# A change to a kernel

A Trainium2 kernel in raw Bass for eight cores. Each change is traced through the code before it is run; then its result is given, and at the end why.

## The reference

~~~python
import numpy as np
import jax
import jax.numpy as jnp
def _softmax(x, axis=-1):
    return jax.nn.softmax(x, axis=axis)
def _gelu(x):
    return jax.nn.gelu(x, approximate=True)
def _silu(x):
    return jax.nn.silu(x)
def _sigmoid(x):
    return jax.nn.sigmoid(x)
def _layernorm(x, axis=-1, eps=1e-05):
    m = jnp.mean(x, axis=axis, keepdims=True)
    v = jnp.var(x, axis=axis, keepdims=True)
    return (x - m) / jnp.sqrt(v + eps)
def _scatter_add(tgt, idx, src, axis=0):
    return tgt.at[idx].add(src)
def _segment_sum(src, seg, n):
    return jax.ops.segment_sum(src, seg, n)
kernel_name = 'mk_rec_standalone_d1_rec_r8_0b0195'
def setup_inputs(seed: int=0):
    np.random.seed(seed)
    _w = jnp.asarray
    def _rec_inputs():
        import jax
        import jax.numpy as jnp
        _rk = jax.random.key(seed)
        r_inputs = -0.000849101 + 1.0004 * jax.random.normal(jax.random.fold_in(_rk, 1), (512, 39, 16), jnp.float32)
        return r_inputs
    r_inputs = _rec_inputs()
    def _L0_rec_setup():
        import jax, jax.numpy as jnp
        import numpy as np
        B, F0, D = (256, 39, 16)
        CROSS = [128, 128, 128]
        key = jax.random.key(seed)
        k0, k1, k2, k3 = jax.random.split(key, 4)
        inputs = jax.random.normal(k0, (B, F0, D), dtype=jnp.float32)
        f0 = jax.random.normal(k1, (F0 * F0, CROSS[0]), dtype=jnp.float32) * 0.05
        f1 = jax.random.normal(k2, (CROSS[0] * F0, CROSS[1]), dtype=jnp.float32) * 0.05
        f2 = jax.random.normal(k3, (CROSS[1] * F0, CROSS[2]), dtype=jnp.float32) * 0.05
        return {'inputs': inputs, 'f0': f0, 'f1': f1, 'f2': f2}
    _L0_rec_all = _L0_rec_setup()
    _L0_rec_in = {k: v for k, v in _L0_rec_all.items() if k in ('f0', 'f1', 'f2')}
    del _L0_rec_all
    return {'r_inputs': r_inputs, 'L0_rec_f0': _L0_rec_in['f0'], 'L0_rec_f1': _L0_rec_in['f1'], 'L0_rec_f2': _L0_rec_in['f2']}
def reference(r_inputs, L0_rec_f0, L0_rec_f1, L0_rec_f2):
    import jax
    import jax.numpy as jnp
    def _L0_rec_ref(inputs, f0, f1, f2):
        import jax, jax.numpy as jnp
        import numpy as np
        B, F0, D = (256, 39, 16)
        CROSS = [128, 128, 128]
        filters = [f0, f1, f2]
        x0 = inputs
        xk = inputs
        outs = []
        for W in filters:
            b, f, d = x0.shape
            g = xk.shape[1]
            z = jnp.einsum('bfd,bgd->bfgd', x0, xk).reshape(b, f * g, d)
            cur = jnp.einsum('bpd,pm->bmd', z, W)
            outs.append(cur)
            xk = cur
        result = jnp.concatenate(outs, axis=1)
        return jnp.sum(result, axis=-1)
    y = _L0_rec_ref(r_inputs, L0_rec_f0, L0_rec_f1, L0_rec_f2)
    return y
_drawn_inputs = setup_inputs
def setup_inputs(seed=0):
    import zlib
    import numpy as np
    out = dict(_drawn_inputs(seed))
    spreads = {}
    factors = {}
    for name, (base, spread) in spreads.items():
        noise = np.random.default_rng([zlib.crc32(name.encode()), seed]).standard_normal(out[name].shape)
        drawn = base * np.exp(spread * noise) if base else spread * noise
        out[name] = jnp.asarray(drawn.astype(out[name].dtype))
    for name, factor in factors.items():
        out[name] = (out[name] * factor).astype(out[name].dtype)
    return out
~~~

## The kernel

This version passes the check below. Lines that stand in the diff are not repeated here, as marked.

~~~python
from contextlib import ExitStack
import concourse.bass as bass
from concourse import mybir
ALU = mybir.AluOpType
ACT = mybir.ActivationFunctionType
F32 = mybir.dt.float32
F32R = mybir.dt.float32r
BF16 = mybir.dt.bfloat16
AX_X = mybir.AxisListType.X
NCORES = 8
BATCH, F, D, M = 512, 39, 16, 128
B = BATCH // NCORES
N = B * D
P = 128
SHIFTS = F // 2 + 1
# ... lines 16 to 25 stand in the diff
F1 = F + 1
GF = 4
PIECES = [(f, min(GF, F - f)) for f in range(0, F, GF)]
NG = len(PIECES)
# ... lines 30 to 38 stand in the diff
S_AT = {step: k for k, step in enumerate(S_STEPS)}
V_OF = [[i for i in range(NG) if KINDS[j][i] == "v"] for j in range(TILES)]
S_OF = [[i for i in range(NG) if KINDS[j][i] == "s"] for j in range(TILES)]
# ... lines 42 to 67 stand in the diff
Y3_SUM_AT = (6, 6)
ADDS = [[(g, g - 1) for g in range(1, len(groups))] for groups in S_OF]
A_TILES = [j for j in range(TILES) if "a" in KINDS[j]]
S_MAX = [max(len(groups) for groups in S_OF[i::2]) for i in range(2)]
def added_at(j, g):
# ... lines 73 to 79 stand in the diff
        def ps(name):
# ... lines 81 to 91 stand in the diff
        x1l = sb("x1l", [P, N], F32R)
        xcol = sb("xcol", [P, TILES * F])
        acc = [sb(f"acc{i}", [P, CHAINS * M]) for i in range(2)]
        prod = [[sb(f"prod{i}_{g}", [P, GF * M]) for g in range(S_MAX[i])] for i in range(2)]
        first_group = sb("first_group", [P, GF * M])
        q = [sb(f"q{i}", [P, M]) for i in range(2)]
        x2 = [sb(f"x2{i}", [P, M]) for i in range(2)]
        xd = sb("xd", [P, TILES * BT * F1])
        S = sb("S", [P, F1, B])
        y1 = sb("y1", [P, B])
        y3s = sb("y3s", [BH, 2, M])
        zeros = sb("zeros", [P, WARM_COLS], BF16)
        table = sb("table", [1, 8], BF16)
        vbank = [ps(f"vbank{i}") for i in range(RING)]
# ... lines 106 to 118 stand in the diff
        xcol_loaded = sem("xcol_loaded")
        xd_loaded = sem("xd_loaded")
        w0sym_ready = sem("w0sym_ready")
        z_ready = sem("z_ready")
        l1_done = sem("l1_done")
        x1h_ready = sem("x1h_ready")
# ... lines 125 to 133 stand in the diff
        s_done = sem("s_done")
        first_sum_ready = sem("first_sum_ready")
        sum_ready = sem("sum_ready")
        adds_done = [sem(f"adds_done{j}") for j in range(TILES)]
        q_ready = sem("q_ready")
        x2_ready = sem("x2_ready")
        S_full = sem("S_full")
        S_stored = sem("S_stored")
        y3_full = sem("y3_full")
        y3_first = sem("y3_first")
        y3_summed = sem("y3_summed")
        y_stored = sem("y_stored")
        def cols(f, n):
            return slice(f * M, (f + n) * M)
        def S_in(j, part):
            f0, f1 = S_PARTS[j][part]
            return Sbanks[j][part][:, 0:BT * (f1 - f0)].rearrange("p (b f) -> p f b", f=f1 - f0)
# ... lines 151 to 178 stand in the diff
            sp.wait_ge(l1_free, NB)
            sp.dma_start(y12t[0:M, :], y1[:, :]).then_inc(y_stored, 16)
            sp.wait_ge(y3_summed, QUADS - 1)
            sp.dma_start(y3[0:BH, :], y3s[:, 0, :]).then_inc(y_stored, 16)
            sp.wait_ge(S_stored, TILES - 1 + len(S_PARTS[-1]))
            sp.dma_start(y12t[M:2 * M, :], S[:, F, :]).then_inc(y_stored, 16)
            sp.wait_ge(y3_summed, 2 * (QUADS - 1))
            sp.dma_start(y3[BH:B, :], y3s[:, 1, :]).then_inc(y_stored, 16)
# ... lines 187 to 203 stand in the diff
                if KINDS[j][i] == "v":
# ... lines 205 to 220 stand in the diff
                    pe.wait_ge(s_done, k - RING + 1)
                out = bank[k % RING][:, 0:n * M]
# ... lines 223 to 235 stand in the diff
                else:
                    pe.matmul(out, l, wh, start=True, stop=False)
                    pe.matmul(out, h, wh, start=False, stop=False)
                    pe.matmul(out, h, wl, start=False, stop=True).then_inc(full, 1)
            def sum_d(j):
                pe.wait_ge(x2_ready, j + 1)
# ... lines 242 to 250 stand in the diff
                              start=True, stop=True).then_inc(S_full, 1)
            def keep_warm(bank, n):
                for _ in range(n):
                    pe.matmul(bank[:, 0:WARM_COLS], zeros[:, 0:P], zeros[:, :], start=True, stop=True)
            def fields_to_y3(half):
                for part in range(len(W2_LOADS)):
                    pe.wait_ge(w2_loaded[part], 16)
                if half:
                    pe.wait_ge(y3_summed, QUADS - 1)
                for f in range(F):
                    if half == 0 and f == 0:
                        pe.wait_ge(S_stored, TILES // 2)
                    if half == 1 and f in [f0 for f0, _ in S_PARTS[-1]]:
                        pe.wait_ge(S_stored, TILES + [f0 for f0, _ in S_PARTS[-1]].index(f))
                    quad = f % QUADS
                    mm = pe.matmul(y3bank[BH * quad:BH * (quad + 1), 0:M], S[:, f, half * BH:(half + 1) * BH],
                                   w2raw[:, cols(f, 1)], start=(f < QUADS), stop=(f >= F - QUADS))
# ... lines 268 to 278 stand in the diff
                    fields_to_y3(0)
            pe.wait_ge(s_done, len(S_STEPS))
            keep_warm(sbank[0], WARM_LAST)
            sum_d(TILES - 1)
            fields_to_y3(1)
        @block.scalar
        def _(act):
            def head_w1(i):
# ... lines 287 to 296 stand in the diff
                    act.activation(S[:, f0:f1, j * BT:(j + 1) * BT], S_in(j, part), ACT.Copy).then_inc(S_stored, 1)
            def first_y3(half):
                act.wait_ge(y3_full, half + 1)
                act.activation(y3s[:, half, :], y3bank[0:BH, 0:M], ACT.Copy).then_inc(y3_first, 1)
            def wait_until_free(j, g):
                if j >= 2 and g == len(S_OF[j - 2]) - 1:
                    act.wait_ge(q_ready, j - 1)
                elif j >= 2 and g < len(S_OF[j - 2]):
                    act.wait_ge(adds_done[j - 2], added_at(j - 2, g))
            def scale(j, i):
                k = S_AT[j, i]
                f, n = PIECES[i]
                if KINDS[j][i] == "a":
                    if A_TILES.index(j):
                        act.wait_ge(first_sum_ready, A_TILES.index(j))
                    out = first_group
                else:
                    g = S_OF[j].index(i)
                    out = prod[j % 2][g]
                    wait_until_free(j, g)
                act.wait_ge(s_full, k + 1)
                for e in range(n):
# ... lines 319 to 340 stand in the diff
                    first_y3(0)
            store_S(TILES - 1)
# ... lines 343 to 373 stand in the diff
                    if quad == 1:
                        dve.wait_ge(y3_first, half + 1)
                    else:
                        dve.wait_ge(y3_summed, half * (QUADS - 1) + quad - 1)
                    dve.tensor_tensor(y3s[:, half, :], y3bank[BH * quad:BH * (quad + 1), 0:M], y3s[:, half, :],
                                      ALU.add).then_inc(y3_summed, 1)
            def scale_and_sum(j, i):
                k = V_AT[j, i]
                f, n = PIECES[i]
                if i == V_OF[j][0] and j >= 2:
                    dve.wait_ge(sum_ready, j - 1)
                if i == V_OF[j][0] and j in A_TILES:
                    dve.wait_ge(s_done, S_AT[j, KINDS[j].index("a")] + 1)
                    dve.tensor_tensor(acc[j % 2][:, :], first_group[:, 0:HALF], first_group[:, HALF:2 * HALF],
                                      ALU.add).then_inc(first_sum_ready, 1)
                dve.wait_ge(v_full, k + 1)
                for e in range(n):
                    a = acc[j % 2][:, e % CHAINS * M:(e % CHAINS + 1) * M]
                    x = xcol[:, j * F + f + e:j * F + f + e + 1]
                    src = vbank[k % RING][:, e * M:(e + 1) * M]
                    if i == V_OF[j][0] and e < CHAINS and j not in A_TILES:
                        op = dve.tensor_scalar(a, src, x, None, ALU.mult)
                    else:
                        if i == V_OF[j][0] and e < CHAINS:
                            dve.wait_ge(first_sum_ready, A_TILES.index(j) + 1)
                        else:
                            dve.wait_ge(v_ops, V_OPS[k] + e + 1 - CHAINS)
                        op = dve.scalar_tensor_tensor(a, src, x, a, ALU.mult, ALU.add)
                    op.then_inc(v_ops, 1)
            def fold(j):
                dve.wait_ge(v_ops, V_OPS[V_AT[j, V_OF[j][-1]] + 1])
                if j >= 2:
                    dve.wait_ge(S_full, j - 1)
                dve.tensor_tensor(x2[j % 2][:, :], acc[j % 2][:, 0:M], acc[j % 2][:, M:2 * M],
                                  ALU.add).then_inc(sum_ready, 1)
            def finish_x2(j):
# ... lines 410 to 434 stand in the diff
                    sum_y1(Y1_AT[j, i])
                for tile in FOLD_AT.get((j, i), []):
                    fold(tile)
                for tile in FINISH_AT.get((j, i), []):
                    finish_x2(tile)
                if (j, i) == Y3_SUM_AT:
                    sum_y3(0)
            fold(TILES - 1)
            finish_x2(TILES - 1)
# ... lines 444 to 458 stand in the diff
                if k:
                    pool.wait_ge(adds_done[j], k)
                p, o = prod[j % 2][into], prod[j % 2][other]
                pool.tensor_tensor(p[:, :], o[:, :], p[:, :], ALU.add).then_inc(adds_done[j], 1)
            def fold(j):
                adds = ADDS[j]
                p = prod[j % 2][adds[-1][0]]
                pool.wait_ge(adds_done[j], len(adds))
                pool.tensor_tensor(p[:, 0:HALF], p[:, 0:HALF], p[:, HALF:2 * HALF], ALU.add).then_inc(adds_done[j], 1)
                if j >= 2:
                    pool.wait_ge(x2_ready, j - 1)
# ... lines 470 to 492 stand in the diff
    from concourse.bass_utils import run_bass_kernel_spmd
    x_all = np.asarray(r_inputs)
    f0 = np.asarray(L0_rec_f0).reshape(F, F, M)
    w0 = np.zeros((2, PT * SPT, F, M), f0.dtype)
    fs = np.arange(F)
    for s in range(SHIFTS):
        w0[0, s] = f0[fs, (fs + s) % F]
# ... lines 500 to 528 stand in the diff
        out.append(np.concatenate([res["y12t"].T, res["y3"]], axis=1))
    return np.ascontiguousarray(np.concatenate(out, axis=0))
~~~

## The check

Each version is built for the chip and then run in the instruction-level simulator with its race detector on. The run must end, and the outputs must be finite and agree with the reference within bounds. A version can fail by a data race, a semaphore race, a deadlock, NaN or inf, wrong values, a read of memory that it has not written, or a refusal by the build. The simulator fills memory that was never written with NaN and refuses most reads of bytes that still belong to an earlier tile.

## Change 1, to the kernel above

~~~diff
--- before.py
+++ after.py
@@ -16,10 +16,14 @@
 SPT = P // F
 ROWS = SPT * F
 PT = -(-SHIFTS // SPT)
-BLOCKS = [(0, 128), (128, 128), (256, 256), (512, 512)]
-NB = len(BLOCKS)
-X_CUT = 4
-W0_PARTS = [(0, 2), (2, 4), (4, 6), (6, 7)]
+BW = N // 2
+NB = N // BW
+HEADS = 4
+HW = N // HEADS
+REST_ROW = 64
+ROWS_HL = REST_ROW + F
+SEL = F + SPT * PT - 1
+W0_PARTS = [(0, 1), (1, 3), (3, 5), (5, 7)]
 TILE = 128
 TILES = N // TILE
 BT = TILE // D
@@ -30,9 +34,8 @@
 HALF = GF * M // 2
 S_PARTS = [[(0, F1)]] * (TILES - 1) + [[(0, 8), (8, F1)]]
 CHAINS = 2
-KINDS = ["svsvsvsvsv"] * 2 + ["asvsvsvssv", "svsvsvsvsv", "asvsvsvsvv", "asvsvsvssv", "asvsvsvsvv", "assvsvsvvv"]
-STEPS = [(j, i - j) for i in range(NG + 1) for j in (0, 1) if 0 <= i - j < NG]
-STEPS += [(j, i) for j in range(2, TILES) for i in range(NG)]
+KINDS = ["svsvsvsvsv", "svsvsvsvvv"] * 3 + ["svsvsvsvsv", "ssvsvsvvvv"]
+STEPS = [(j, i) for j in range(TILES) for i in range(NG)]
 V_STEPS = [(j, i) for j, i in STEPS if KINDS[j][i] == "v"]
 S_STEPS = [(j, i) for j, i in STEPS if KINDS[j][i] != "v"]
 V_AT = {step: k for k, step in enumerate(V_STEPS)}
@@ -42,26 +45,20 @@
 V_OPS = [sum(PIECES[i][1] for _, i in V_STEPS[:k]) for k in range(len(V_STEPS) + 1)]
 RING = 3
 W2_LOADS = [(i, min(i + 2, NG)) for i in range(0, NG, 2)]
-X_C_BEFORE = 8
 WARM, WARM_LAST, WARM_COLS = 40, 40, 128
-L1_AFTER = {2: 0, 3: 2}
-L1_AT = {(0, 0): (1, 0, PT), (1, 6): (2, 0, PT), (2, 3): (3, 0, 1), (2, 5): (3, 1, 2), (2, 7): (3, 2, 3), (2, 8): (3, 3, 4),
-         (2, 9): (3, 4, 5), (3, 1): (3, 5, 6), (3, 2): (3, 6, 7)}
-Z_AT = {(1, 3): (2, 0, 3), (0, 5): (2, 3, 7), (1, 9): (3, 0, 1), (2, 1): (3, 1, 2), (2, 3): (3, 2, 4), (2, 5): (3, 4, 5),
-        (2, 7): (3, 5, 6), (2, 9): (3, 6, 7)}
-Y1_AT = {(0, 1): 0, (1, 1): 1, (1, 7): 2, (3, 5): 3}
-X1H_AT = {(1, 6): 2, (3, 3): 3}
-X1L_AT = {(1, 7): 2, (3, 4): 3}
-W1H_AT = {(0, 0): [4], (1, 0): [6], (0, 2): [7], (1, 2): [8], (0, 4): [9]}
-W1H_BY_POOL = 5
-W1H_BY_ACT = [i for i in range(NG) if i != W1H_BY_POOL]
-W1L_BY_POOL = [3, 6, 7, 9]
-W1L_BY_DVE = [i for i in range(NG) if i not in W1L_BY_POOL]
-W1L_AT = {(0, 1): 4, (1, 1): 5, (0, 5): 8}
-SUM_AT = {(3, 0): 0, (4, 2): 1, (4, 7): 2, (5, 3): 3, (6, 3): 4, (7, 2): 5, (7, 9): 6}
-STORE_AT = {(3, 6): 0, (4, 4): 1, (4, 8): 2, (5, 6): 3, (6, 6): 4, (7, 3): 5, (7, 9): 6}
-FOLD_AT = {(1, 9): [0, 1], (3, 1): [2], (4, 3): [3], (5, 1): [4], (6, 1): [5], (7, 2): [6]}
-FINISH_AT = {(2, 7): [0], (3, 3): [1], (3, 9): [2], (4, 7): [3], (5, 7): [4], (6, 7): [5], (7, 4): [6]}
+SHIFTED = [(0, -1), (0, 0), (0, 1), (1, -1)] + [(0, t) for t in range(2, PT)] + [(1, t) for t in range(PT)]
+SHIFT_AT = {item: u for u, item in enumerate(SHIFTED)}
+AHEAD = 5
+SEL_BY_DVE = [-1, 0]
+SEL_BY_POOL = [(1, 4), (4, PT)]
+X1L_AT = {(1, 1): 1}
+Y1_AT = {(2, 1): 1}
+SUM_AT = {(2, 0): 0, (3, 0): 1, (4, 0): 2, (5, 0): 3, (6, 0): 4, (7, 0): 5, (7, 9): 6}
+STORE_AT = {(2, 4): 0, (3, 4): 1, (4, 4): 2, (5, 4): 3, (6, 4): 4, (7, 3): 5, (7, 9): 6}
+FOLD_AT = {(j + 1, 1): [j] for j in range(TILES - 2)}
+FOLD_AT[7, 2] = [6]
+FINISH_AT = {(j + 1, 7): [j] for j in range(TILES - 2)}
+FINISH_AT[7, 4] = [6]
 QUADS = 4
 BH = B // 2
 Y3_AT = (6, 2)
@@ -73,7 +70,7 @@
     return max(k + 1 for k, add in enumerate(ADDS[j]) if g in add)
 def rows_of(t):
     return F * min(SPT, SHIFTS - SPT * t)
-def cin(nc, xblocks, xcols, xdiag, w0, w1, w2, y12t, y3):
+def cin(nc, xrows, selects, xcols, xdiag, w0, w1, w2, y12t, y3):
     with ExitStack() as ctx:
         def sb(name, shape, dt=F32):
             return ctx.enter_context(nc.sbuf_tensor(name, shape, dt))
@@ -81,11 +78,16 @@
             return ctx.enter_context(nc.psum_tensor(name, [P, GF * M], F32))
         def sem(name):
             return ctx.enter_context(nc.semaphore(name))
-        xrep = [sb(f"xrep{k}", [ROWS, PT + 1, w]) for k, (_, w) in enumerate(BLOCKS)]
-        w0pair = sb("w0pair", [ROWS, PT, 2, M])
+        xrow = sb("xrow", [F, N])
+        xhl = sb("xhl", [ROWS_HL, N], F32R)
+        selraw = sb("selraw", [ROWS_HL, SEL])
+        sel = sb("sel", [ROWS_HL, PT + 1, ROWS], F32R)
+        base = sb("base", [ROWS, N])
+        z = sb("z", [ROWS, PT, N])
+        w0pair = sb("w0pair", [P, PT, 2, M])
         w0sym = sb("w0sym", [ROWS, PT, M])
-        staging = sb("staging", [P, F * M])
-        w1raw, w2raw = staging, staging
+        w1raw = sb("w1raw", [P, F * M])
+        w2raw = sb("w2raw", [P, F * M])
         w1h = sb("w1h", [P, F * M], F32R)
         w1l = sb("w1l", [P, F * M], F32R)
         x1h = sb("x1h", [P, N], F32R)
@@ -106,13 +108,21 @@
         sbank = [ps(f"sbank{i}") for i in range(RING)]
         l1bank = ps("l1bank")
         Sbank = ps("Sbank")
-        Sbanks = [[l1bank if j in (1, 3) else Sbank, sbank[1]] for j in range(TILES)]
+        Sbanks = [[l1bank if j in (0, 2) else Sbank, sbank[1]] for j in range(TILES)]
         y3bank = l1bank
-        l1out = [bank[:, 0:w] for bank, (_, w) in zip((l1bank, Sbank, l1bank, l1bank), BLOCKS)]
+        l1out = [l1bank[:, :], Sbank[:, :]]
+        shift_banks = [vbank[0], sbank[0], vbank[1], sbank[1], vbank[2], sbank[2]]
         zeros_ready = sem("zeros_ready")
         table_ready = sem("table_ready")
-        xa_loaded = [sem(f"xa_loaded{i}") for i in range(2)]
-        x_loaded = [sem(f"x_loaded{k}") for k in range(NB)]
+        x_loaded = sem("x_loaded")
+        sel_loaded = sem("sel_loaded")
+        gap_ready = sem("gap_ready")
+        head_ready = sem("head_ready")
+        rest_ready = sem("rest_ready")
+        sel_dve_ready = sem("sel_dve_ready")
+        sel_pool_ready = sem("sel_pool_ready")
+        shift_full = sem("shift_full")
+        base_ready = sem("base_ready")
         w0_loaded = [sem(f"w0_loaded{i}") for i in range(len(W0_PARTS))]
         w1_loaded = [sem(f"w1_loaded{i}") for i in range(NG)]
         w2_loaded = [sem(f"w2_loaded{i}") for i in range(len(W2_LOADS))]
@@ -125,9 +135,7 @@
         x1l_ready = sem("x1l_ready")
         l1_free = sem("l1_free")
         w1h_ready = sem("w1h_ready")
-        w1h_pool_ready = sem("w1h_pool_ready")
-        w1l_dve_ready = sem("w1l_dve_ready")
-        w1l_pool_ready = sem("w1l_pool_ready")
+        w1l_ready = sem("w1l_ready")
         v_full = sem("v_full")
         v_ops = sem("v_ops")
         s_full = sem("s_full")
@@ -151,28 +159,29 @@
         def load_w1(engine, i):
             f, n = PIECES[i]
             engine.dma_start(w1raw[:, cols(f, n)], w1[:, cols(f, n)]).then_inc(w1_loaded[i], 16)
-        def load_x(engine, k):
-            engine.dma_start(xrep[k][:, :, :], xblocks[k][:, :, :]).then_inc(x_loaded[k], 16)
+        def shift_bank(k, t):
+            return shift_banks[SHIFT_AT[k, t] % len(shift_banks)]
+        def cols_of(k):
+            return slice(k * BW, (k + 1) * BW)
+        def sel_in(t0, t1):
+            pitch = [SEL, ROWS_HL]
+            if t0 < 0:
+                return bass.AP(selraw, 0, [pitch, [0, SPT], [1, F]])
+            return bass.AP(selraw, SPT * t0, [pitch, [SPT, t1 - t0], [1, SPT], [1, F]])
+        def sel_out(t0, t1):
+            if t0 < 0:
+                return sel[:, 0, :].rearrange("p (s f) -> p s f", f=F)
+            return sel[:, t0 + 1:t1 + 1, :].rearrange("p t (s f) -> p t s f", f=F)
         block = ctx.enter_context(nc.Block())
         @block.sync
         def _(sp):
-            for part, (c0, c1) in enumerate(((0, X_CUT), (X_CUT, PT + 1))):
-                sp.dma_start(xrep[0][:, c0:c1, :], xblocks[0][:, c0:c1, :]).then_inc(xa_loaded[part], 16)
+            sp.dma_start(xrow[:, :], xrows[:, :]).then_inc(x_loaded, 16)
             for part, (t0, t1) in enumerate(W0_PARTS):
                 sp.dma_start(w0pair[:, t0:t1, :, :], w0[:, t0:t1, :, :]).then_inc(w0_loaded[part], 16)
-            load_w1(sp, 0)
-            load_x(sp, 1)
-            load_w1(sp, 1)
-            load_w1(sp, 2)
+            for i in range(NG):
+                load_w1(sp, i)
             sp.dma_start(xcol[:, :], xcols[:, :]).then_inc(xcol_loaded, 16)
-            for i in range(3, NG):
-                if i == X_C_BEFORE:
-                    load_x(sp, 2)
-                load_w1(sp, i)
-            load_x(sp, 3)
             sp.dma_start(xd[:, :], xdiag[:, :]).then_inc(xd_loaded, 16)
-            sp.wait_ge(w1l_dve_ready, len(W1L_BY_DVE))
-            sp.wait_ge(w1l_pool_ready, len(W1L_BY_POOL))
             for part, (i0, i1) in enumerate(W2_LOADS):
                 at = slice(PIECES[i0][0] * M, sum(PIECES[i1 - 1]) * M)
                 sp.dma_start(w2raw[:, at], w2[:, at]).then_inc(w2_loaded[part], 16)
@@ -187,17 +196,31 @@
             sp.wait_ge(y_stored, 4 * 16)
         @block.tensor
         def _(pe):
-            def layer1(k, t0, t1):
-                if k in L1_AFTER and t0 == 0:
-                    pe.wait_ge(l1_free, L1_AFTER[k] + 1)
-                for t in range(t0, t1):
-                    r = rows_of(t)
-                    if k == 0 and t in [a for a, _ in W0_PARTS]:
-                        pe.wait_ge(w0sym_ready, [a for a, _ in W0_PARTS].index(t) + 1)
-                    pe.wait_ge(z_ready, k * PT + t + 1)
-                    mm = pe.matmul(l1out[k], w0sym[0:r, t, :], xrep[k][0:r, t + 1, :],
-                                   start=(t == 0), stop=(t == PT - 1))
-                if t1 == PT:
+            def shift(k, t):
+                u = SHIFT_AT[k, t]
+                if t < 0:
+                    pe.wait_ge(rest_ready, (k + 1) * HEADS // NB)
+                if u < len(SEL_BY_DVE):
+                    pe.wait_ge(sel_dve_ready, u + 1)
+                elif k == 0 and t in [a for a, _ in SEL_BY_POOL]:
+                    pe.wait_ge(sel_pool_ready, [a for a, _ in SEL_BY_POOL].index(t) + 1)
+                if u >= len(shift_banks):
+                    was = SHIFTED[u - len(shift_banks)]
+                    if was[1] < 0:
+                        pe.wait_ge(base_ready, was[0] + 1)
+                    else:
+                        pe.wait_ge(z_ready, was[0] * PT + was[1] + 1)
+                r = rows_of(max(t, 0))
+                pe.matmul(shift_bank(k, t)[0:r, :], sel[:, t + 1, 0:r], xhl[:, cols_of(k)],
+                          start=True, stop=True).then_inc(shift_full, 1)
+            def layer1(k, t):
+                r = rows_of(t)
+                if k == 0 and t in [a for a, _ in W0_PARTS]:
+                    pe.wait_ge(w0sym_ready, [a for a, _ in W0_PARTS].index(t) + 1)
+                pe.wait_ge(z_ready, k * PT + t + 1)
+                mm = pe.matmul(l1out[k], w0sym[0:r, t, :], z[0:r, t, cols_of(k)],
+                               start=(t == 0), stop=(t == PT - 1))
+                if t == PT - 1:
                     mm.then_inc(l1_done, 1)
             def scores(j, i):
                 f, n = PIECES[i]
@@ -205,16 +228,10 @@
                     k, bank, full = V_AT[j, i], vbank, v_full
                 else:
                     k, bank, full = S_AT[j, i], sbank, s_full
-                if j < 2 and i == 0:
-                    pe.wait_ge(w1h_ready, 1)
-                    pe.wait_ge(x1h_ready, j + 1)
-                elif j == 0:
-                    if i in W1L_BY_POOL:
-                        pe.wait_ge(w1l_pool_ready, W1L_BY_POOL.index(i) + 1)
-                    else:
-                        pe.wait_ge(w1l_dve_ready, W1L_BY_DVE.index(i) + 1)
-                if j >= 2 and i == 0 and j * TILE in [c for c, _ in BLOCKS]:
-                    pe.wait_ge(x1l_ready, [c for c, _ in BLOCKS].index(j * TILE) + 1)
+                if j == 0:
+                    pe.wait_ge(w1l_ready, i + 1)
+                if i == 0 and j * TILE % BW == 0:
+                    pe.wait_ge(x1l_ready, j * TILE // BW + 1)
                 if k >= RING and KINDS[j][i] == "v":
                     pe.wait_ge(v_ops, V_OPS[k - RING + 1])
                 elif k >= RING:
@@ -223,13 +240,7 @@
                 at = slice(j * TILE, (j + 1) * TILE)
                 h, l = x1h[:, at], x1l[:, at]
                 wh, wl = w1h[:, cols(f, n)], w1l[:, cols(f, n)]
-                if j < 2 and i == 0:
-                    pe.matmul(out, h, wh, start=True, stop=False)
-                    pe.wait_ge(x1l_ready, j + 1)
-                    pe.matmul(out, l, wh, start=False, stop=False)
-                    pe.wait_ge(w1l_dve_ready, 1)
-                    pe.matmul(out, h, wl, start=False, stop=True).then_inc(full, 1)
-                elif i % 2 == 0:
+                if i % 2 == 0:
                     pe.matmul(out, h, wh, start=True, stop=False)
                     pe.matmul(out, h, wl, start=False, stop=False)
                     pe.matmul(out, l, wh, start=False, stop=True).then_inc(full, 1)
@@ -242,9 +253,9 @@
                 if j == 0:
                     pe.wait_ge(xd_loaded, 16)
                 if j < 2:
-                    pe.wait_ge(l1_free, (2, NB)[j])
+                    pe.wait_ge(l1_free, j + 1)
                 else:
-                    pe.wait_ge(S_stored, j - 1 if j < 5 else j)
+                    pe.wait_ge(S_stored, j - 1 if j < 4 else j)
                 x = xd[:, j * BT * F1:(j + 1) * BT * F1].rearrange("p (b f) -> p b f", f=F1)
                 for part, (f0, f1) in enumerate(S_PARTS[j]):
                     pe.matmul(Sbanks[j][part][:, 0:BT * (f1 - f0)], x2[j % 2][:, :], x[:, :, f0:f1],
@@ -268,11 +279,16 @@
                 mm.then_inc(y3_full, 1)
             pe.wait_ge(zeros_ready, 1)
             keep_warm(vbank[0], WARM)
-            layer1(0, 0, PT)
+            for item in SHIFTED[:AHEAD]:
+                shift(*item)
+            todo = SHIFTED[AHEAD:]
+            for k in range(NB):
+                for t in range(PT):
+                    layer1(k, t)
+                    if todo:
+                        shift(*todo.pop(0))
             for j, i in STEPS:
                 scores(j, i)
-                if (j, i) in L1_AT:
-                    layer1(*L1_AT[j, i])
                 if (j, i) in SUM_AT:
                     sum_d(SUM_AT[j, i])
                 if (j, i) == Y3_AT:
@@ -287,10 +303,15 @@
                 f, n = PIECES[i]
                 act.wait_ge(w1_loaded[i], 16)
                 act.activation(w1h[:, cols(f, n)], w1raw[:, cols(f, n)], ACT.Copy).then_inc(w1h_ready, 1)
+            def head_x(part):
+                at = slice(part * HW, (part + 1) * HW)
+                act.activation(xhl[0:F, at], xrow[:, at], ACT.Copy).then_inc(head_ready, 1)
+            def copy_base(k):
+                act.wait_ge(shift_full, SHIFT_AT[k, -1] + 1)
+                act.activation(base[:, cols_of(k)], shift_bank(k, -1)[0:ROWS, :], ACT.Copy).then_inc(base_ready, 1)
             def head_x1(k):
-                c, w = BLOCKS[k]
                 act.wait_ge(l1_done, k + 1)
-                act.activation(x1h[:, c:c + w], l1out[k], ACT.Copy).then_inc(x1h_ready, 1)
+                act.activation(x1h[:, cols_of(k)], l1out[k], ACT.Copy).then_inc(x1h_ready, 1)
             def store_S(j):
                 for part, (f0, f1) in enumerate(S_PARTS[j]):
                     act.wait_ge(S_full, j + part + 1)
@@ -319,22 +340,27 @@
                     op = act.activation(out[:, e * M:(e + 1) * M], sbank[k % RING][:, e * M:(e + 1) * M],
                                         ACT.Copy, scale=xcol[:, j * F + f + e:j * F + f + e + 1])
                 op.then_inc(s_done, 1)
+            act.dma_start(selraw[:, :], selects[:, :]).then_inc(sel_loaded, 16)
             act.wait_ge(zeros_ready, 1)
             act.activation(table[:, :], zeros[0:1, 0:8], ACT.Copy).then_inc(table_ready, 1)
-            head_w1(0)
+            act.wait_ge(gap_ready, 1)
+            act.wait_ge(x_loaded, 16)
+            head_x(0)
+            head_x(1)
+            head_x(2)
+            copy_base(0)
+            head_x(3)
+            copy_base(1)
+            for i in range(8):
+                head_w1(i)
             head_x1(0)
-            head_w1(1)
-            head_w1(2)
+            head_w1(8)
+            head_w1(9)
             head_x1(1)
-            head_w1(3)
             act.wait_ge(xcol_loaded, 16)
             for j, i in STEPS:
                 if KINDS[j][i] != "v":
                     scale(j, i)
-                for piece in W1H_AT.get((j, i), []):
-                    head_w1(piece)
-                if (j, i) in X1H_AT:
-                    head_x1(X1H_AT[j, i])
                 if (j, i) in STORE_AT:
                     store_S(STORE_AT[j, i])
                 if (j, i) == Y3_SUM_AT:
@@ -343,31 +369,25 @@
             first_y3(1)
         @block.vector
         def _(dve):
-            def products(k, t0, t1):
-                for t in range(t0, t1):
-                    r = rows_of(t)
-                    if k == 0 and t in (0, X_CUT - 1):
-                        dve.wait_ge(xa_loaded[0 if t == 0 else 1], 16)
-                    elif t == 0:
-                        dve.wait_ge(x_loaded[k], 16)
-                    z = xrep[k][0:r, t + 1, :]
-                    dve.tensor_tensor(z, xrep[k][0:r, 0, :], z, ALU.mult).then_inc(z_ready, 1)
-            def rest_w1(i):
-                f, n = PIECES[i]
-                if i == W1H_BY_POOL:
-                    dve.wait_ge(w1h_pool_ready, 1)
-                else:
-                    dve.wait_ge(w1h_ready, W1H_BY_ACT.index(i) + 1)
-                dve.tensor_tensor(w1l[:, cols(f, n)], w1raw[:, cols(f, n)], w1h[:, cols(f, n)].bitcast(F32),
-                                  ALU.subtract).then_inc(w1l_dve_ready, 1)
+            def rest_x(part):
+                at = slice(part * HW, (part + 1) * HW)
+                dve.wait_ge(head_ready, part + 1)
+                dve.tensor_tensor(xhl[REST_ROW:ROWS_HL, at], xrow[:, at], xhl[0:F, at].bitcast(F32),
+                                  ALU.subtract).then_inc(rest_ready, 1)
+            def products(k, t):
+                r = rows_of(t)
+                if t == 0:
+                    dve.wait_ge(base_ready, k + 1)
+                dve.wait_ge(shift_full, SHIFT_AT[k, t] + 1)
+                dve.tensor_tensor(z[0:r, t, cols_of(k)], shift_bank(k, t)[0:r, :], base[0:r, cols_of(k)],
+                                  ALU.mult).then_inc(z_ready, 1)
             def rest_x1(k):
-                c, w = BLOCKS[k]
                 dve.wait_ge(x1h_ready, k + 1)
-                dve.tensor_tensor(x1l[:, c:c + w], l1out[k], x1h[:, c:c + w].bitcast(F32),
+                dve.tensor_tensor(x1l[:, cols_of(k)], l1out[k], x1h[:, cols_of(k)].bitcast(F32),
                                   ALU.subtract).then_inc(x1l_ready, 1)
             def sum_y1(k):
-                c, w = BLOCKS[k]
-                dve.tensor_reduce(y1[:, c // D:(c + w) // D], l1out[k].rearrange("p (b d) -> p b d", d=D),
+                at = slice(k * BW // D, (k + 1) * BW // D)
+                dve.tensor_reduce(y1[:, at], l1out[k].rearrange("p (b d) -> p b d", d=D),
                                   AX_X, ALU.add).then_inc(l1_free, 1)
             def sum_y3(half):
                 for quad in range(1, QUADS):
@@ -410,25 +430,24 @@
                 dve.wait_ge(sum_ready, j + 1)
                 dve.wait_ge(q_ready, j + 1)
                 dve.tensor_tensor(x2[j % 2][:, :], x2[j % 2][:, :], q[j % 2][:, :], ALU.add).then_inc(x2_ready, 1)
-            products(0, 0, PT)
-            for part, (t0, t1) in enumerate(W0_PARTS):
-                dve.wait_ge(w0_loaded[part], 16)
-                dve.tensor_tensor(w0sym[:, t0:t1, :], w0pair[:, t0:t1, 0, :], w0pair[:, t0:t1, 1, :],
-                                  ALU.add).then_inc(w0sym_ready, 1)
-            rest_w1(0)
+            dve.wait_ge(sel_loaded, 16)
+            dve.tensor_copy(sel_out(-1, 0), sel_in(-1, 0)).then_inc(sel_dve_ready, 1)
+            dve.tensor_copy(sel_out(0, 1), sel_in(0, 1)).then_inc(sel_dve_ready, 1)
+            for part in range(HEADS):
+                dve.wait_ge(x_loaded, 16)
+                rest_x(part)
+            for t in range(PT):
+                products(0, t)
+            for t in range(4):
+                products(1, t)
             rest_x1(0)
-            products(1, 0, PT)
-            rest_w1(1)
-            rest_w1(2)
-            rest_x1(1)
+            for t in range(4, PT):
+                products(1, t)
+            sum_y1(0)
             dve.wait_ge(xcol_loaded, 16)
             for j, i in STEPS:
                 if KINDS[j][i] == "v":
                     scale_and_sum(j, i)
-                if (j, i) in W1L_AT:
-                    rest_w1(W1L_AT[j, i])
-                if (j, i) in Z_AT:
-                    products(*Z_AT[j, i])
                 if (j, i) in X1L_AT:
                     rest_x1(X1L_AT[j, i])
                 if (j, i) in Y1_AT:
@@ -444,15 +463,16 @@
             sum_y3(1)
         @block.gpsimd
         def _(pool):
-            def head_w1(i):
-                f, n = PIECES[i]
-                pool.wait_ge(w1_loaded[i], 16)
-                pool.tensor_copy(w1h[:, cols(f, n)], w1raw[:, cols(f, n)]).then_inc(w1h_pool_ready, 1)
+            def symmetrise(part):
+                t0, t1 = W0_PARTS[part]
+                pool.wait_ge(w0_loaded[part], 16)
+                pool.tensor_tensor(w0sym[:, t0:t1, :], w0pair[0:ROWS, t0:t1, 0, :], w0pair[0:ROWS, t0:t1, 1, :],
+                                   ALU.add).then_inc(w0sym_ready, 1)
             def rest_w1(i):
                 f, n = PIECES[i]
-                pool.wait_ge(w1h_ready, W1H_BY_ACT.index(i) + 1)
+                pool.wait_ge(w1h_ready, i + 1)
                 pool.tensor_tensor(w1l[:, cols(f, n)], w1raw[:, cols(f, n)], w1h[:, cols(f, n)].bitcast(F32),
-                                   ALU.subtract).then_inc(w1l_pool_ready, 1)
+                                   ALU.subtract).then_inc(w1l_ready, 1)
             def add(j, k):
                 into, other = ADDS[j][k]
                 pool.wait_ge(s_done, S_AT[j, S_OF[j][into]] + 1)
@@ -470,23 +490,19 @@
                 pool.wait_ge(adds_done[j], len(adds) + 1)
                 pool.tensor_tensor(q[j % 2][:, :], p[:, 0:M], p[:, M:2 * M], ALU.add).then_inc(q_ready, 1)
             pool.memset(zeros[:, :], 0.0).then_inc(zeros_ready, 1)
-            rest_w1(W1L_BY_POOL[0])
-            head_w1(W1H_BY_POOL)
-            for i in W1L_BY_POOL[1:3]:
+            pool.memset(xhl[F // 32 * 32:REST_ROW, :], 0.0).then_inc(gap_ready, 1)
+            pool.wait_ge(sel_loaded, 16)
+            for t0, t1 in SEL_BY_POOL:
+                pool.tensor_copy(sel_out(t0, t1), sel_in(t0, t1)).then_inc(sel_pool_ready, 1)
+            for part in range(len(W0_PARTS)):
+                symmetrise(part)
+            for i in range(NG):
                 rest_w1(i)
-            for j in (0, 1):
-                add(j, 0)
-            rest_w1(W1L_BY_POOL[3])
-            for k in (1, 2, 3):
-                for j in (0, 1):
-                    add(j, k)
-            for j in (0, 1):
-                fold(j)
-            for j in range(2, TILES):
+            for j in range(TILES):
                 for k in range(len(ADDS[j])):
                     add(j, k)
                 fold(j)
-_INS = ["xblk0", "xblk1", "xblk2", "xblk3", "xcols", "xdiag", "w0", "w1", "w2"]
+_INS = ["xrows", "selects", "xcols", "xdiag", "w0", "w1", "w2"]
 def kernel(r_inputs, L0_rec_f0, L0_rec_f1, L0_rec_f2):
     import numpy as np
     import concourse.bacc as bacc
@@ -500,29 +516,28 @@
         if s:
             w0[1, s] = f0[(fs + s) % F, fs]
     w0 = w0.reshape(2, PT, ROWS, M).transpose(2, 1, 0, 3)
+    w0 = np.concatenate([w0, np.zeros((P - ROWS, PT, 2, M), w0.dtype)])
+    selects = np.zeros((ROWS_HL, SEL), f0.dtype)
+    for c in range(SEL):
+        selects[[c % F, REST_ROW + c % F], c] = 1
     w1, w2 = (np.asarray(w).reshape(F, M, M).transpose(1, 0, 2).reshape(M, F * M) for w in (L0_rec_f1, L0_rec_f2))
     in_maps = []
     for core in range(NCORES):
         x = x_all[core * B:(core + 1) * B]
         rows = x.transpose(1, 0, 2).reshape(F, N)
-        shifted = np.stack([rows[(fs + s) % F] for s in range(PT * SPT)])
-        shifted = shifted.reshape(PT, ROWS, N).transpose(1, 0, 2)
-        base = np.tile(rows, (SPT, 1))[:, None, :]
-        xrep = np.concatenate([base, shifted], axis=1)
-        blocks = [xrep[:, :, c:c + w] for c, w in BLOCKS]
         tiles = x.transpose(0, 2, 1).reshape(TILES, TILE, F)
         xcols = tiles.transpose(1, 0, 2).reshape(TILE, -1)
         diag = np.zeros((TILE, TILES, BT, F1), x.dtype)
         for b in range(BT):
             diag[b * D:(b + 1) * D, :, b, :F] = tiles[:, b * D:(b + 1) * D, :].transpose(1, 0, 2)
             diag[b * D:(b + 1) * D, :, b, F] = 1
-        arrays = (*blocks, xcols, diag.reshape(TILE, -1), w0, w1, w2)
+        arrays = (rows, selects, xcols, diag.reshape(TILE, -1), w0, w1, w2)
         in_maps.append({n: np.ascontiguousarray(a) for n, a in zip(_INS, arrays)})
     nc = bacc.Bacc("TRN2", target_bir_lowering=False)
     args = [nc.dram_tensor(n, a.shape, F32, kind="ExternalInput").ap() for n, a in in_maps[0].items()]
     y12t = nc.dram_tensor("y12t", (2 * M, B), F32, kind="ExternalOutput").ap()
     y3 = nc.dram_tensor("y3", (B, M), F32, kind="ExternalOutput").ap()
-    cin(nc, args[0:NB], *args[NB:], y12t, y3)
+    cin(nc, *args, y12t, y3)
     r = run_bass_kernel_spmd(nc, in_maps, core_ids=list(range(NCORES)))
     out = []
     for res in r.results:
~~~

### Trace

1. Hunks in order.
- Constants: `BLOCKS` gives way to `BW=512, NB=2, HEADS=4, HW=256`, `REST_ROW=64`, `ROWS_HL=103`, `SEL=39+21-1=59`. W0 parts become (0,1),(1,3),(3,5),(5,7).
- Schedule: no "a" kinds, plain tile order, new `SHIFTED` list, new SUM/STORE/FOLD/FINISH tables.
- Buffers: `xrow, xhl, selraw, sel, base, z` are new; `w1raw` and `w2raw` split; `w0pair` has 128 rows.
- PSUM: `Sbanks` uses l1bank for tiles 0 and 2; `l1out` is l1bank and Sbank; six ring banks serve as `shift_banks`.
- Semaphores: x/sel/gap/head/rest/base/shift are new; `w1l_ready` is single.
- SP: new load order, waits before W2 removed.
- PE: `shift`, new `layer1`, simpler `scores`, new `sum_d` thresholds.
- ACT: `head_x`, `copy_base`, all W1 heads, a selects DMA.
- DVE: select copies, `rest_x`, products from PSUM.
- Pool: gap memset, select copies, `symmetrise`, all W1 rests.
- Host: new arrays.

2. SBUF bytes per partition. xrow+xhl+base 12288; selraw 236; sel 8·117·4=3744; z 28672; w0pair 7168; w0sym 3584; four W buffers 4·19968=79872; x1h+x1l 8192; xcol 1248; acc 2048; prod (5+4)·2048=18432; first_group 2048; q and x2 2048; xd 10240; S 10240; y1 256; y3s 1024; zeros and table 272. The total is 191612. The Trainium skill's SBUF page gives about 208 KiB usable, or 212992, so there is room. PSUM is 3+3+2=8 banks.

3. Select values. `selects[[c % F, REST_ROW + c % F], c] = 1`. `sel_in(t,..)` reads column 3t+s+f, largest 18+2+38=58 < 59. So output row s·39+f receives field (f+3t+s)%39, head plus rest; t=-1 uses step 0 over s and gives field f. This matches `w0[0, s] = f0[fs, (fs + s) % F]` and the swapped half. `sel_out(1,4)` covers indices 2..4, `(4,7)` 5..7, DVE covers 0 and 1: all eight written, disjoint.

4. Are all 103 rows of `xhl` initialised? Head writes 0..38, rest writes 64..102, and the memset covers `F // 32 * 32`=32 to 63. Rows 32..38 overlap with the head; ACT holds `act.wait_ge(gap_ready, 1)` before `head_x(0)`, so the memset lands first. Rows 39..63 reach PE as finite zeros, ordered through gap, head, rest. selraw is loaded in full, zeros in 39..63.

5. Legality of new operands. `rest_x` has both SBUF inputs at partition 0, so the different-quadrant hang condition is absent; its output starts at 64. `products` has one PSUM and one SBUF input. Pool touches only SBUF. The shift matmul has K=103, 117 or 78 stationary columns, 512 moving columns, one bank. The stationary column count is odd at 117 in F32R, and a memset writes an F32R tile; the Trainium skill does not say either is refused. These remain a residual doubt.

6. Numerics: the rounded head plus the rounded remainder, each multiplied by 1.0 into fp32 PSUM, rebuilds x closely. `w0sym` by `z` is an F32 matmul as before.

7. Shift order: u=0 (0,-1), 1 (0,0), 2 (0,1), 3 (1,-1), 4..8 (0,2..6), 9..15 (1,0..6). u=0 waits `rest_ready`≥1·4//2=2, that is columns 0..511; u=3 waits 4. Select waits: u0 DVE 1, u1 DVE 2, (0,1) Pool 1, (0,4) Pool 2. Every later reader follows those on PE.

8. Could a shift overwrite an unread bank? u=6 waits `base_ready`≥1; u=7 waits z≥1; u=8 z≥2; u=9, reusing (1,-1), waits `base_ready`≥2; u=10 z≥3; u=15, reusing (1,0), z≥8. DVE increments z in order (0,0..6),(1,0..6), so each count names the right product.

9. Start-up cycle? ACT: heads 0..2, `copy_base(0)` needs shift 1, which needs rest 2, which DVE gives after heads 0 and 1. Then head 3, rest 4, u3, `copy_base(1)` at `shift_full`≥4. PE issues u0..u4, then layer1(0,0) needs z 1. layer1(0,4) needs u6, issued after layer1(0,1). layer1(1,0) needs z 8, u9, issued after layer1(0,4). u15 follows layer1(1,3). layer1(1,4) needs z 12, behind `rest_x1(0)`, behind `head_x1(0)`, which needs only l1_done 1 and the W1 loads. No cycle.

10. `w0sym` waits: starts 0,1,3,5 give 1..4, matched by four `symmetrise` calls. `w0pair[0:ROWS]` is loaded for 128 rows, host-padded from 117.

11. Ring banks passing to scores: `if k >= RING` skips the first three uses. PE has by then waited z≥14 in layer1(1,6), and base 2 at u9, so every shift bank was read.

12. W1: head order 0..9 on ACT matches `w1h_ready`≥i+1 on Pool and `w1l_ready`≥i+1 on PE during tile 0. x1l waits are 1 at tile 0 and 2 at tile 4; the second `rest_x1` is at (1,1), after `head_x1(1)`. The removed W2 waits protected the shared staging; the buffers are now separate.

13. Layer-1 banks. l1bank is read by ACT, then DVE rest through x1h_ready 1, then `sum_y1(0)`. sum_d(0) waits l1_free 1 and writes l1bank. sum_d(1) waits 2 and writes Sbank; `sum_y1(1)` sits at DVE (2,1), PE is at (3,0). sum_d(2), l1bank, waits S_stored 1. sum_d(3), Sbank, waits 2. sum_d(4), Sbank, waits 4, which covers store 3. Tiles 5, 6 and 7 wait 5, 6 and 7. y3 into l1bank waits S_stored≥4, past tile 2's store and covering tiles 0..3.

14. Fold timing. x2_ready 1 comes at DVE (1,7), before PE sum_d(0) at (2,0) can pass; DVE fold(2) at (3,1) needs S_full 1. fold(3) at (4,1) needs 2, from PE (3,0), which needs finish(1) at (2,7). fold(6) at (7,2) needs 5, from PE (6,0); fold(7) needs 6, from (7,0). ACT stores at (j+2,4) follow PE (j+2,0); store 5 at (7,3) follows (7,0), store 6 at (7,9) follows sum_d(6). All advance.

15. acc reuse: tile 7's first v step (i=2) waits sum_ready 6, given by fold(5) at (6,1). prod reuse: S counts are 5 for even tiles and 4 for odd, matching `S_MAX`. The three-field group i=9 is always "v", so Pool never reads unwritten prod columns. With `A_TILES` empty, every accumulator starts with `tensor_scalar`, and `first_group` is never read.

16. Host: seven `_INS` match seven inputs of `cin`.

17. No ordering or coverage fault was found. The riskiest new access is the reuse of the six ring banks by shifts; `pe.wait_ge(z_ready, was[0] * PT + was[1] + 1)` and the base wait close it. A build refusal over the F32R operands is the chief remaining doubt. The forecast is that the version passes.

Verdict before the run: it passes the check (chance of passing: 73 in 100).

### Result

The version was refused by the build.

~~~text
AssertionError: memset: ap has dtype dt.float32r, which MEMSET cannot write (the compiler back end fails NEFF generation with NCC_IXCG864, an ISA check); memset a float32 bitcast of the access pattern instead, ap.bitcast(dt.float32), which fills it with the constant's float32 bits (a float32r matmul truncates the low 12 mantissa bits of whatever the tile holds)
  line 540, in kernel: cin(nc, *args, y12t, y3)
  line 464, in cin: @block.gpsimd
  line 493, in _: pool.memset(xhl[F // 32 * 32:REST_ROW, :], 0.0).then_inc(gap_ready, 1)
~~~

## Trying a fix

Step 5 of the trace already noticed that "a memset writes an F32R tile" but left it as a doubt. The message settles it: `xhl` is `F32R`, MEMSET cannot write dt.float32r (NCC_IXCG864), and the fill of rows 32 to 63 must go through a float32 bitcast.

~~~diff
--- before.py
+++ after.py
@@ -491,5 +491,5 @@
                 pool.tensor_tensor(q[j % 2][:, :], p[:, 0:M], p[:, M:2 * M], ALU.add).then_inc(q_ready, 1)
             pool.memset(zeros[:, :], 0.0).then_inc(zeros_ready, 1)
-            pool.memset(xhl[F // 32 * 32:REST_ROW, :], 0.0).then_inc(gap_ready, 1)
+            pool.memset(xhl[F // 32 * 32:REST_ROW, :].bitcast(F32), 0.0).then_inc(gap_ready, 1)
             pool.wait_ge(sel_loaded, 16)
             for t0, t1 in SEL_BY_POOL:
~~~

The bitcast keeps the same rows, bytes and semaphore, and zero bits are zero in either format, so the memset is accepted and PE reads finite zeros. No buffer grows. The refusal stopped the build inside the Pool block, after the PE, ACT and DVE blocks had been traced, so later refusals could only come from the rest of Pool or the checks after it. The handover of banks and the select copies through `bass.AP` stay the main risk. Chance of passing: 77 in 100.

The patched version failed with a data race.

~~~text
RaceCondition: Serialization hazard (Pool instruction with Q7 core 2 writing SBUF partitions 32-47 then Pool instruction with Q7 core 0 writing SBUF partitions 32-47): the earlier instruction is Pool instruction #5 and engine Pool is only synchronized with Pool instructions through #4 when the current instruction issues; two Q7 cores both reading, or both writing, the same 16 SBUF partitions at the same time can corrupt data and hang the Pool engine (seen on trn2 hardware). Make the Pool engine wait for the earlier instruction's completion before it issues the current one.
Earlier instruction:
I-1428 :  PL Memset out=[dt.bfloat16@zeros_set:[[128, 128], [1, 128]]] mode=Const constant=0  update:S[zeros_ready]++1
Current instruction:
I-1429 :  PL Memset out=[dt.float32@xhl_set+32768:[[1024, 32], [1, 1024]]] mode=Const constant=0  update:S[gap_ready]++1
~~~

### A second try, on top of the first

The first cause was right: the dtype refusal is gone, and the race it hid now shows. The memset of `zeros` starts at partition 0, so its Q7 core 2 writes partitions 32-47. The memset of `xhl` starts at `F // 32 * 32` = 32, and cores count from the operand's start, so its core 0 writes the same partitions. Pool is synchronized only through #4 while #5 is the earlier memset: program order does not join the cores. The change's new memset brought this in. The same slip follows at once: the select copies start at 0 again and put cores 2 and 3 on 32-63, with only `sel_loaded` between. Pool must wait for `zeros_ready` before the gap memset and for `gap_ready` after it. All printed later Pool operands start at 0, so two waits suffice.

~~~diff
--- before.py
+++ after.py
@@ -491,5 +491,7 @@
                 pool.tensor_tensor(q[j % 2][:, :], p[:, 0:M], p[:, M:2 * M], ALU.add).then_inc(q_ready, 1)
             pool.memset(zeros[:, :], 0.0).then_inc(zeros_ready, 1)
+            pool.wait_ge(zeros_ready, 1)
             pool.memset(xhl[F // 32 * 32:REST_ROW, :].bitcast(F32), 0.0).then_inc(gap_ready, 1)
+            pool.wait_ge(gap_ready, 1)
             pool.wait_ge(sel_loaded, 16)
             for t0, t1 in SEL_BY_POOL:
~~~

Each wait names the completion of the Pool instruction just before it, so no two cores share partitions 32-63, and neither can deadlock because the increment depends on nothing later. The counts of `zeros_ready` and `gap_ready` stay 1, and the waits of PE and ACT are unchanged. Later hazards in the bank handover or in the tile schedule were not reached in the last run, and they carry the remaining risk. Chance of passing: 82 in 100.

The patched version passed the check.

The run confirms both waits together with the bitcast; no run tested the wait on `gap_ready` alone, and the patched version was not run on a chip. The patch cures both faults and keeps the change. Filling `xhl` from partition 0 to `REST_ROW` would also align the cores, since ACT writes the head rows only after `gap_ready`.

## Why change 1 failed

The rule that decides the refusal comes from the build's message: MEMSET may not write a float32r access pattern. The bitcast is a cure, because the bytes written are the bits of float32 zero, and zero survives the truncation that the message describes. Before the change no printed line filled an F32R tile by memset.

The second rule comes from the race report: two Q7 cores must not both write, or both read, the same 16 partitions at once. The Trainium skill's GPSIMD page adds that consecutive Pool instructions are no barrier between the cores. What protected the kernel before was that its printed Pool operands all start at partition 0, so each core kept to the same partitions from one instruction to the next.

On a chip. The build refuses this version, so no program exists and nothing reaches a chip.

The trace in hindsight. Step 5 went wrong. It noticed that "a memset writes an F32R tile" and left this as "a residual doubt", though the build refuses it; step 4 had already relied on that memset to fill the gap rows. The printed code gave a warning: in the changed code `xhl` and `sel` are otherwise written only as F32R outputs of `activation`, `tensor_copy` and `tensor_tensor`, and the memset kept from before, on `zeros`, writes BF16.

Step 5 also tested Pool only for touching SBUF. It did not ask which core serves partition 32 in an operand that starts there, so step 17's claim that "No ordering or coverage fault was found" missed the second fault as well.

Step 17 did name a build refusal over F32R operands as the chief doubt, yet spread it over all such operands instead of this one. The odd stationary count of 117, the other half of that doubt, stands in the patched version, which passed. The SBUF sum of 191612 bytes, the bank reuse waits and the start-up order recount correctly.

To carry over. When a change adds a memset, check the dtype of the access pattern it writes: MEMSET may not write a float32r access pattern, a memset through a float32 bitcast is a cure, and acceptance of float32r as an output of copies or activations says nothing about MEMSET. On Pool, check its start partition too. Where it makes one core write, or read, 16 partitions that another core may still be writing, or reading, for an earlier Pool instruction, either wait for that earlier instruction or choose start partitions that keep each core on the same partitions.
